# A change to a kernel

A Trainium2 kernel in Tile. Each change is traced through the code before it is run; then its result is given, and at the end why.

## The inputs

From the reference program:

~~~python
kernel_name = 'mk_seq_postln_d1_jaxref_r8_41ce86'
_drawn_inputs = setup_inputs
def setup_inputs(seed: int=0):
    np.random.seed(seed)
    _w = jnp.asarray
    def _L0_attn_setup():
        import jax, jax.numpy as jnp
        import numpy as np
        HEADS = 16
        DIM_HEAD = 64
        B, T, C = (4, 256, 128)
        def apply_rope(x):
            d = x.shape[-1]
            seq_len = x.shape[1]
            inv_freq = 1.0 / 10000.0 ** (jnp.arange(0, d, 2, dtype=jnp.float32) / d)
            pos = jnp.arange(seq_len, dtype=jnp.float32)
            ang = pos[:, None] * inv_freq[None, :]
            sin = jnp.sin(ang)[None]
            cos = jnp.cos(ang)[None]
            x1, x2 = (x[..., 0::2], x[..., 1::2])
            rot = jnp.stack([x1 * cos - x2 * sin, x1 * sin + x2 * cos], axis=-1)
            return rot.reshape(x.shape)
        key = jax.random.key(seed)
        ks = jax.random.split(key, 6)
        inner = HEADS * DIM_HEAD
        w = 0.02
        return {'x': jax.random.normal(ks[0], (B, T, C), dtype=jnp.float32), 'Wq': jax.random.normal(ks[1], (C, inner), dtype=jnp.float32) * w, 'Wk': jax.random.normal(ks[2], (C, inner), dtype=jnp.float32) * w, 'Wv': jax.random.normal(ks[3], (C, inner), dtype=jnp.float32) * w, 'Wo': jax.random.normal(ks[4], (inner, C), dtype=jnp.float32) * w, 'bo': jnp.zeros((C,), dtype=jnp.float32)}
    _L0_attn_in = _L0_attn_setup()
    def _L0_ffn_setup():
        import jax, jax.numpy as jnp
        import numpy as np
        B, S, H, E, K, I = (4, 256, 128, 8, 2, 512)
        GATE_EPS = 1e-06
        LN_EPS = 1e-05
        key = jax.random.key(seed)
        k0, k1, k2, k3 = jax.random.split(key, 4)
        x = jax.random.normal(k0, (B, S, H), jnp.float32)
        gate_w = jax.random.normal(k1, (E, H), jnp.float32) * np.float32(np.sqrt(2.0 / (H + E)))
        expert_bias = jnp.zeros((E,), jnp.float32)
        w_up = jax.random.normal(k2, (E, I, H), jnp.float32) * np.float32(np.sqrt(2.0 / (H + I)))
        w_down = jax.random.normal(k3, (E, H, I), jnp.float32) * np.float32(np.sqrt(2.0 / (H + I)))
        return {'x': x, 'gate_w': gate_w, 'expert_bias': expert_bias, 'w_up': w_up, 'w_down': w_down}
    _L0_ffn_in = _L0_ffn_setup()
    _d = {'L0_attn_x': _L0_attn_in['x'], 'L0_attn_Wq': _L0_attn_in['Wq'], 'L0_attn_Wk': _L0_attn_in['Wk'], 'L0_attn_Wv': _L0_attn_in['Wv'], 'L0_attn_Wo': _L0_attn_in['Wo'], 'L0_attn_bo': _L0_attn_in['bo'], 'L0_ffn_gate_w': _L0_ffn_in['gate_w'], 'L0_ffn_expert_bias': _L0_ffn_in['expert_bias'], 'L0_ffn_w_up': _L0_ffn_in['w_up'], 'L0_ffn_w_down': _L0_ffn_in['w_down']}
    _x0 = _d['L0_attn_x']
    _d['L0_attn_x'] = jax.random.normal(jax.random.fold_in(jax.random.key(seed), 1), (8, 512, 128), dtype=_x0.dtype)
    del _x0
    return _d
def setup_inputs(seed=0):
    import zlib
    import numpy as np
    out = dict(_drawn_inputs(seed))
    spreads = {'L0_attn_bo': (0.0, 0.1), 'L0_ffn_expert_bias': (0.0, 0.1)}
    factors = {'L0_attn_Wq': 8.0, 'L0_attn_Wk': 8.0}
    for name, (base, spread) in spreads.items():
        noise = np.random.default_rng([zlib.crc32(name.encode()), seed]).standard_normal(out[name].shape)
        drawn = base * np.exp(spread * noise) if base else spread * noise
        out[name] = jnp.asarray(drawn.astype(out[name].dtype))
    for name, factor in factors.items():
        out[name] = (out[name] * factor).astype(out[name].dtype)
    return out
~~~

## The kernel

This version passes the check below. Parts that the changes do not touch are left out, as marked.

~~~python
from contextlib import ExitStack
import numpy as np
import concourse.bass as bass
import concourse.tile as tile
from concourse import mybir
from concourse._compat import with_exitstack
from concourse.bass import IndirectOffsetOnAxis
from concourse.masks import make_identity
F32 = mybir.dt.float32
F16 = mybir.dt.float16
BF16 = mybir.dt.bfloat16
I32 = mybir.dt.int32
U32 = mybir.dt.uint32
AF = mybir.ActivationFunctionType
ALU = mybir.AluOpType
AX = mybir.AxisListType
P = 128
B, T, C = 8, 512, 128
NT = T // P
HEADS, HD = 16, 64
INNER = HEADS * HD
NPAIR = HEADS // 2
E, I, K = 8, 512, 2
NI = I // P
TOK = B * T
SX = 16.0
SW = 1024.0
SQ = 8.0
SO = 64.0
MS = 16.0
# ... lines 31 to 38 stand in the diff
    shape = list(ap.shape)
    shape.insert(axis, n)
    return ap.unsqueeze(axis).to_broadcast(shape)
@with_exitstack
def moe_transformer_kernel(ctx: ExitStack, tc: tile.TileContext, x, xT, wq, wk, wv, wo, bo, gwT, ebias, wuT, wdT, ropec, ropes, out, dbg=None):
    nc = tc.nc
    PS = bass.MemoryType.PSUM
    cpool = ctx.enter_context(tc.tile_pool(name="cpool", bufs=1))
    dpool = ctx.enter_context(tc.tile_pool(name="dpool", bufs=1, space=bass.MemoryType.DRAM))
    ident = cpool.tile([P, P], F32, tag="ident", name="ident")
    make_identity(nc, ident)
    cosT = cpool.tile([P, T], F32, tag="cosT", name="cosT")
    sinT = cpool.tile([P, T], F32, tag="sinT", name="sinT")
    nc.sync.dma_start(cosT, ropec)
    nc.sync.dma_start(sinT, ropes)
    cmask = cpool.tile([P, T], F32, tag="cmask", name="cmask")
    nc.gpsimd.memset(cmask, 0.0)
    nc.gpsimd.affine_select(
        cmask[:, T - P :], cmask[:, T - P :], pattern=[[-1, P]], compare_op=ALU.is_ge, fill=-1.0e30, base=0, channel_multiplier=1
    )
    triu = cpool.tile([P, P], BF16, tag="triu", name="triu")
    nc.gpsimd.memset(triu, 1.0)
    nc.gpsimd.affine_select(triu, triu, pattern=[[1, P]], compare_op=ALU.is_gt, fill=0.0, base=0, channel_multiplier=-1)
    ones16 = cpool.tile([P, P], BF16, tag="ones16", name="ones16")
    nc.gpsimd.memset(ones16, 1.0)
    iota8 = cpool.tile([P, E], F32, tag="iota8", name="iota8")
    nc.gpsimd.iota(iota8, pattern=[[1, E]], base=0, channel_multiplier=0, allow_small_or_imprecise_dtypes=True)
    toki = cpool.tile([P, B * NT], F32, tag="toki", name="toki")
    nc.gpsimd.iota(toki, pattern=[[P * K, B * NT]], base=0, channel_multiplier=K, allow_small_or_imprecise_dtypes=True)
    gw = cpool.tile([P, E], F32, tag="gw", name="gw")
    nc.sync.dma_start(gw, gwT)
    eb_b = cpool.tile([P, E], F32, tag="eb_b", name="eb_b")
    nc.sync.dma_start(eb_b, ebias.unsqueeze(0).to_broadcast([P, E]))
    wts = cpool.tile([P, B * NT, K], F32, tag="wts", name="wts")
    base = cpool.tile([P, E], F32, tag="base", name="base")
    nc.vector.memset(base, 0.0)
    Dbuf = dpool.tile([E * CAP, DW], F16, tag="Dbuf", name="Dbuf")
    Zbuf = dpool.tile([TOK * K + NTILE * P, C], F32, tag="Zbuf", name="Zbuf")
    W16 = dpool.tile([E, P, 4 * I], F16, tag="W16", name="W16")
    fill = cpool.tile([P, DW], F16, tag="fill", name="fill")
    nc.vector.memset(fill, 0.0)
    for e in range(E):
        nc.scalar.dma_start(Dbuf[e * CAP : e * CAP + P, :], fill)
    ident16 = cpool.tile([P, P], F16, tag="ident16", name="ident16")
    nc.vector.tensor_copy(ident16, ident)
    identb = cpool.tile([P, P], F16, tag="identb", name="identb")
    nc.vector.tensor_scalar_mul(identb, ident, BIG)
    dmask = cpool.tile([P, P], F16, tag="dmask", name="dmask")
    nc.gpsimd.memset(dmask, 0.0)
    nc.gpsimd.affine_select(dmask, dmask, pattern=[[1, P]], compare_op=ALU.is_ge, fill=-60000.0, base=0, channel_multiplier=-1)
    mhalf = cpool.tile([P, 4 * NT], F32, tag="mhalf", name="mhalf")
    nc.gpsimd.memset(mhalf, -0.5)
    X1 = dpool.tile([TOK, C], F32, tag="X1", name="X1")
    bo_b = cpool.tile([P, C], F32, tag="bo_b", name="bo_b")
    nc.sync.dma_start(bo_b, bo.unsqueeze(0).to_broadcast([P, C]))
    wqkv_h = cpool.tile([P, 3, INNER], F16, tag="wqkv_h", name="wqkv_h")
    wqkv_l = cpool.tile([P, 3, INNER], F16, tag="wqkv_l", name="wqkv_l")
    wo_h = cpool.tile([P, NPAIR, C], F16, tag="wo_h", name="wo_h")
    wo_l = cpool.tile([P, NPAIR, C], F16, tag="wo_l", name="wo_l")
    attn = ctx.enter_context(ExitStack())
    stage = attn.enter_context(tc.tile_pool(name="stage", bufs=2))
    p2 = attn.enter_context(tc.tile_pool(name="p2", bufs=2))
    psp = attn.enter_context(tc.tile_pool(name="psp", bufs=2, space=PS))
    def split(dst_h, dst_l, src, scale):
        nc.scalar.activation(dst_h, src, AF.Copy, scale=scale)
        nc.vector.scalar_tensor_tensor(dst_l, src, scale, dst_h, ALU.mult, ALU.subtract)
    for i, w in enumerate((wq, wk, wv)):
        for hf in range(2):
            cs = slice(hf * T, hf * T + T)
            st = stage.tile([P, T], F32, tag="st", name="st")
            nc.sync.dma_start(st, w[:, cs])
            split(wqkv_h[:, i, cs], wqkv_l[:, i, cs], st, SW)
    for hf in range(2):
# ... lines 112 to 272 stand in the diff
        for t in range(NT):
            nc.vector.bn_stats(st6[:, t], src[:, t])
            nc.vector.bn_aggr(mv[:, t], st6[:, t])
        rs = p2.tile([P, NT], F32, tag="rs" + tag, name="rs")
        ve = p2.tile([P, NT], F32, tag="ve" + tag, name="ve")
        nt = p2.tile([P, NT], F32, tag="nt" + tag, name="nt")
        nc.vector.tensor_scalar_add(ve, mv[:, :, 1], 1e-5)
        nc.gpsimd.tensor_tensor(rs, ve, mhalf[:, 0:NT], ALU.pow)
        nc.vector.tensor_tensor(nt, rs, rs, ALU.mult)
        nc.vector.scalar_tensor_tensor(nt, nt, -0.5, ve, ALU.mult, ALU.mult)
# ... lines 283 to 306 stand in the diff
        nc.sync.dma_start(st[:, 1], wdT[:, e].rearrange("p b c -> p (b c)"))
# ... lines 308 to 313 stand in the diff
        nc.vector.tensor_scalar_mul(D[:, :, 0:C], xb, SX)
        nc.vector.scalar_tensor_tensor(D[:, :, C : 2 * C], xb, SX, D[:, :, 0:C], ALU.mult, ALU.subtract)
        pt = psp.tile([P, NT, P], F32, tag="proj", name="pt")
        for t in range(NT):
# ... lines 318 to 328 stand in the diff
            nc.vector.max(m8[:, t], L[:, t])
            nc.vector.max_index(i8[:, t], m8[:, t], L[:, t])
# ... lines 331 to 336 stand in the diff
        nc.vector.tensor_tensor(den, ex[:, :, 0], ex[:, :, 1], ALU.add)
        nc.vector.scalar_tensor_tensor(den, z, 1e-6, den, ALU.mult, ALU.add)
        nc.vector.reciprocal(den, den)
        nc.vector.tensor_tensor(wts[:, b * NT : b * NT + NT], ex[:, :, 0:K], bc(den, 2, K), ALU.mult)
        ef = p2.tile([P, NT, K], F32, tag="ef", name="ef")
        nc.vector.tensor_copy(ef, i8[:, :, 0:K])
# ... lines 343 to 348 stand in the diff
        nc.vector.tensor_tensor(Cc, O[:, :, 0], O[:, :, 1], ALU.add)
        pk = psp.tile([P, NT + 1, E], F32, tag="proj", name="pk")
        for t in range(NT + 1):
            for t2 in range(t):
# ... lines 353 to 358 stand in the diff
        nc.vector.tensor_tensor(base, pk[:, NT], base, ALU.add)
        nc.vector.tensor_tensor(O, O, bc(rk, 2, K), ALU.mult)
        sl = p2.tile([P, NT, K], F32, tag="sl", name="sl")
        nc.vector.tensor_reduce(sl, O, AX.X, ALU.add)
        si = p2.tile([P, NT, K], I32, tag="si", name="si")
        nc.vector.tensor_copy(si, sl)
        for t in range(NT):
            for k in range(K):
                nc.gpsimd.indirect_dma_start(
# ... lines 368 to 390 stand in the diff
    mps = ctx.enter_context(tc.tile_pool(name="mps", bufs=2, space=PS))
    def tt(name, shape=(NTILE,), dt=F32):
        return tpool.tile([P, *shape], dt, tag=name, name=name)
    V = nc.vector
    i128 = tt("i128", (32 * (CAP // 4096) or CAP // P,))
    NB_ = CAP // P
    nc.gpsimd.iota(i128, pattern=[[P, NB_]], base=0, channel_multiplier=0, allow_small_or_imprecise_dtypes=True)
    jt, pj, dum = tt("jt"), tt("pj"), tt("dum")
    nc.gpsimd.iota(jt, pattern=[[1, NTILE]], base=0, channel_multiplier=0, allow_small_or_imprecise_dtypes=True)
    nc.gpsimd.iota(pj, pattern=[[0, NTILE]], base=0, channel_multiplier=1, allow_small_or_imprecise_dtypes=True)
    nc.gpsimd.iota(dum, pattern=[[P, NTILE]], base=TOK * K, channel_multiplier=1, allow_small_or_imprecise_dtypes=True)
    big = tt("big", (E, NB_))
    V.tensor_tensor(big, bc(base, 2, NB_), bc(i128, 1, E), ALU.is_gt)
    tl, ci, ce = tt("tl", (E,)), tt("ci", (E,)), tt("ce", (E,))
    V.tensor_reduce(tl, big, AX.X, ALU.add)
    V.tensor_copy(ci[:, 0:1], tl[:, 0:1])
    for e in range(1, E):
        V.tensor_tensor(ci[:, e : e + 1], ci[:, e - 1 : e], tl[:, e : e + 1], ALU.add)
    V.tensor_tensor(ce, ci, tl, ALU.subtract)
    lastt = tt("lastt", (1,))
    V.tensor_scalar_add(lastt, ci[:, E - 1 : E], -1.0)
    jj, over = tt("jj"), tt("over")
    V.tensor_scalar(jj, jt, lastt, None, ALU.min)
    V.tensor_scalar(over, jt, lastt, 1.0e6, ALU.is_gt, ALU.mult)
    G = tt("G", (NTILE, E))
    ex_, nj, cj = tt("ex_"), tt("nj"), tt("cj")
    V.tensor_tensor(G, bc(jj, 2, E), bc(ci, 1, NTILE), ALU.is_ge)
    V.tensor_reduce(ex_, G, AX.X, ALU.add)
    V.tensor_tensor(G, bc(ex_, 2, E), bc(iota8, 1, NTILE), ALU.is_equal)
    G2 = tt("G2", (NTILE, E))
    V.tensor_tensor(G2, G, bc(base, 1, NTILE), ALU.mult)
    V.tensor_reduce(nj, G2, AX.X, ALU.add)
    V.tensor_tensor(G2, G, bc(ce, 1, NTILE), ALU.mult)
    V.tensor_reduce(cj, G2, AX.X, ALU.add)
    thr, s0, r, val = tt("thr"), tt("s0"), tt("r"), tt("val")
    V.tensor_tensor(thr, jj, cj, ALU.subtract)
    V.tensor_scalar_mul(thr, thr, float(P))
    V.tensor_scalar_add(s0, nj, -float(P))
    V.tensor_tensor(s0, s0, thr, ALU.min)
    V.tensor_scalar_max(s0, s0, 0.0)
    V.tensor_tensor(r, s0, pj, ALU.add)
    V.tensor_tensor(thr, thr, over, ALU.add)
    V.tensor_tensor(thr, r, thr, ALU.is_ge)
    V.tensor_tensor(val, r, nj, ALU.is_lt)
    V.tensor_tensor(val, val, thr, ALU.mult)
    V.scalar_tensor_tensor(s0, ex_, float(CAP), s0, ALU.mult, ALU.add)
    ti = tt("ti", (NTILE, 2), I32)
    V.tensor_copy(ti[:, :, 0], s0)
    V.tensor_copy(ti[:, :, 1], ex_)
    SP = [mybir.EngineType.SP]
    why = "the table is built in range on the chip"
    for j in range(NTILE):
        row = nc.values_load(ti[0:1, j, 0:1], engines=SP, min_val=0, max_val=E * CAP - P, skip_runtime_bounds_check_because=why)
        ei = nc.values_load(ti[0:1, j, 1:2], engines=SP, min_val=0, max_val=E - 1, skip_runtime_bounds_check_because=why)
        Dt = mpool.tile([P, DW], F16, tag="Dt", name=f"Dt{j}")
        nc.sync.dma_start(Dt, Dbuf[bass.ds(row, P), :])
        w = mpool.tile([P, 2, 2, I], F16, tag="w", name=f"w{j}")
        nc.sync.dma_start(w.rearrange("p a b c -> p (a b c)"), W16[bass.ds(ei, 1)].rearrange("e p c -> p (e c)"))
        meta = Dt[:, 2 * C :].bitcast(F32)
        ia = mpool.tile([P, 1], F32, tag="ia", name="ia")
        ii = mpool.tile([P, 1], I32, tag="ii", name="ii")
        V.scalar_tensor_tensor(ia, meta[:, 1:2], ex_[:, j : j + 1], meta[:, 0:1], ALU.not_equal, ALU.add)
        V.scalar_tensor_tensor(ia, ia, dum[:, j : j + 1], val[:, j : j + 1], ALU.subtract, ALU.mult)
        V.tensor_tensor(ii, ia, dum[:, j : j + 1], ALU.add)
        pt = mps.tile([P, 2, P], F16, tag="pt", name="pt")
        for i in range(2):
            nc.tensor.transpose(pt[:, i], Dt[:, i * C : i * C + C], ident16)
        xt = mpool.tile([P, 2, P], F16, tag="xt", name="xt")
        V.tensor_copy(xt, pt)
        ph = mps.tile([P, NI, P], F32, tag="ph", name="ph")
        for ib in range(NI):
            bs = slice(ib * P, ib * P + P)
            nc.tensor.matmul(ph[:, ib], w[:, 0, 0, bs], xt[:, 0], start=True, stop=False)
            nc.tensor.matmul(ph[:, ib], w[:, 0, 0, bs], xt[:, 1], start=False, stop=False)
            nc.tensor.matmul(ph[:, ib], w[:, 0, 1, bs], xt[:, 0], start=False, stop=True)
        h = mpool.tile([P, NI, P], F32, tag="h", name="h")
        nc.scalar.activation(h, ph, AF.Gelu, scale=1.0 / (SX * SW))
        hh = mpool.tile([P, NI, P], F16, tag="hh", name="hh")
        hl = mpool.tile([P, NI, P], F16, tag="hl", name="hl")
        V.tensor_scalar_mul(hh, h, SH)
        V.scalar_tensor_tensor(hl, h, SH, hh, ALU.mult, ALU.subtract)
        py = mps.tile([P, C], F32, tag="py", name="py")
        for ib in range(NI):
            bs = slice(ib * P, ib * P + P)
            nc.tensor.matmul(py, hh[:, ib], w[:, 1, 0, bs], start=(ib == 0), stop=False)
            nc.tensor.matmul(py, hl[:, ib], w[:, 1, 0, bs], start=False, stop=False)
            nc.tensor.matmul(py, hh[:, ib], w[:, 1, 1, bs], start=False, stop=(ib == NI - 1))
        y = mpool.tile([P, C], F32, tag="y", name="y")
        nc.scalar.activation(y, py, AF.Copy, scale=1.0 / (SH * SW))
# ... lines 480 to 482 left out
    for b in range(B):
        z = mpool.tile([P, NT, K, C], F32, tag="zz", name=f"zz{b}")
        nc.sync.dma_start(z, Zbuf[b * T * K : (b + 1) * T * K, :].rearrange("(t p k) c -> p t k c", p=P, k=K))
        xb = mpool.tile([P, NT, C], F32, tag="xb", name=f"xb{b}")
        nc.sync.dma_start(xb, X1[b * T : b * T + T, :].rearrange("(t p) c -> p t c", p=P))
        m = mpool.tile([P, NT, C], F32, tag="m", name="m")
        f = mpool.tile([P, NT, C], F32, tag="f", name="f")
        for t in range(NT):
            g = b * NT + t
            V.tensor_scalar(m[:, t], z[:, t, 0], wts[:, g, 0:1], None, ALU.mult)
            V.scalar_tensor_tensor(m[:, t], z[:, t, 1], wts[:, g, 1:2], m[:, t], ALU.mult, ALU.add)
        layer_norm(f, m, "b", mpool)
        V.scalar_tensor_tensor(m, xb, 2.0, f, ALU.mult, ALU.add)
        layer_norm(f, m, "c", mpool)
        nc.sync.dma_start(out[b].rearrange("(t p) c -> p t c", p=P), f)
def rope_tables():
    inv = (1.0 / np.float32(10000.0) ** (np.arange(0, HD, 2, dtype=np.float32) / np.float32(HD))).astype(np.float32)
    ang = (np.arange(T, dtype=np.float32)[:, None] * inv[None, :]).astype(np.float32)
    s = np.float32(SQ / (SX * SW))
# ... lines 502 to 507 left out
_OUTS = [((B, T, C), 'float32')]
def layout(inputs):
# ... lines 510 to 512 left out
    return {
        'x': x,
        'xT': x.reshape(TOK, C).T,
# ... lines 516 to 522 left out
        'wuT': a['L0_ffn_w_up'].transpose(2, 0, 1).reshape(C, E * I),
        'wdT': a['L0_ffn_w_down'].transpose(0, 2, 1).reshape(E, NI, P, C).transpose(2, 0, 1, 3),
# ... lines 525 to 527 left out
def kernel(**inputs):
    import concourse.bacc as _bacc
    import concourse.tile as _tile
    from concourse import mybir as _mybir
    from concourse.bass_utils import run_bass_kernel_spmd as _run
    nc = _bacc.Bacc("TRN2", target_bir_lowering=False, num_devices=1)
    arrays, args = {}, []
    for name, a in layout(inputs).items():
        a = np.ascontiguousarray(a)
        arrays[f"in_{name}_dram"] = a
        args.append(nc.dram_tensor(f"in_{name}_dram", a.shape, _mybir.dt.from_np(a.dtype), kind="ExternalInput").ap())
    for i, (shape, dtype) in enumerate(_OUTS):
        dt = _mybir.dt.from_np(np.dtype(dtype))
        args.append(nc.dram_tensor(f"out_{i}_dram", shape, dt, kind="ExternalOutput").ap())
# ... lines 542 to 546 left out
~~~

## The check

Each version is built for the chip and then run in the instruction-level simulator with its race detector on. The run must end, and the outputs must be finite and agree with the reference within bounds. A version can fail by a data race, a semaphore race, a deadlock, NaN or inf, wrong values, a read of memory that it has not written, or a refusal by the build. The simulator fills memory that was never written with NaN and refuses most reads of bytes that still belong to an earlier tile. Tile gives a tile its slot at its first write; tiles of one tag take their slots in the order in which the code first writes them, while other ready work may be reordered; a deadlock over slots is found when the kernel is built. The race detector takes semaphore waits and drains, with what follows from them, as order. Queue order serves between TensorE's matmuls and transposes, except in the row-tile case below; on another engine it does not order a compute instruction's write after an earlier compute instruction's read, whatever the distance. It also counts as data races, when nothing orders them, two engines on one PSUM bank and 32-partition quadrant, reads included; two matmuls from different row tiles of one tiling mode into one bank and quadrant; and two Pool instructions in which different Q7 cores both read or both write the same 16 partitions, the cores being counted from each operand's start partition. A wait on an engine's compute instruction covers its earlier compute instructions. Most reads of SBUF or PSUM bytes last written under another tensor's name are refused, padding included.

## Change 1, to the kernel above

~~~diff
--- before.py
+++ after.py
@@ -31,8 +31,10 @@
 EXPC = 64.0
 BIG = 256.0
 VW = HD + 2
+QA, QB, KA, KB = range(4)
 SH = 16.0
 CAP = B * T
+DVE_BANKS = (4,)
 NTILE = TOK * K // P + E - 1
 DW = 2 * C + 4
 def bc(ap, axis, n):
@@ -112,161 +114,188 @@
         st = stage.tile([P, 4, C], F32, tag="st", name="st")
         nc.sync.dma_start(st, wo[hf * T : hf * T + T, :].rearrange("(p r) c -> r p c", r=P))
         split(wo_h[:, 4 * hf : 4 * hf + 4, :], wo_l[:, 4 * hf : 4 * hf + 4, :], st, SW)
-    NBUF = 3
-    QA, KA, QB, KB, VH, VL = [], [], [], [], [], []
-    for i in range(NBUF):
-        for lst, nm in ((QA, "QA"), (KA, "KA"), (QB, "QB"), (KB, "KB")):
-            lst.append(cpool.tile([P, 4, T], F16, tag=f"{nm}{i}", name=f"{nm}{i}"))
-        VH.append(cpool.tile([P, NT, 4, VW], F16, tag=f"VH{i}", name=f"VH{i}"))
-        VL.append(cpool.tile([P, NT, 4, HD], F16, tag=f"VL{i}", name=f"VL{i}"))
-        nc.gpsimd.memset(QB[i][HD:P], EXPC)
-        nc.gpsimd.memset(KB[i][HD:P], 0.0)
-        nc.gpsimd.memset(KB[i][HD : HD + 2], EXPC)
-        nc.gpsimd.memset(KB[i][HD : HD + 1], -MS)
+    NS, NV = 6, 5
+    ST, VH, VL = [], [], []
+    for i in range(NS):
+        S = cpool.tile([P, 2, 4, T], F16, tag=f"S{i}", name=f"S{i}")
+        ST.append(S)
+        nc.gpsimd.memset(S[HD:P, :, QB], EXPC)
+        nc.gpsimd.memset(S[HD:P, :, KB], 0.0)
+        nc.gpsimd.memset(S[HD : HD + 2, :, KB], EXPC)
+        nc.gpsimd.memset(S[HD : HD + 1, :, KB], -MS)
+    for i in range(NV):
+        VH.append(cpool.tile([P, NT, 2, VW], F16, tag=f"VH{i}", name=f"VH{i}"))
+        VL.append(cpool.tile([P, NT, 2, HD], F16, tag=f"VL{i}", name=f"VL{i}"))
         nc.gpsimd.memset(VH[i][:, :, :, HD:], 1.0)
     xs = {}
     def load_x(b):
         st = stage.tile([P, T], F32, tag="st", name="st")
         nc.sync.dma_start(st, xT[:, b * T : b * T + T])
+        xr = p2.tile([P, NT, C], F32, tag="xr", name=f"xr{b}")
+        nc.sync.dma_start(xr, x[b].rearrange("(t p) c -> p t c", p=P))
         xh = p2.tile([P, T], F16, tag="xh", name=f"xh{b}")
         xl = p2.tile([P, T], F16, tag="xl", name=f"xl{b}")
         split(xh, xl, st, SX)
-        xr = p2.tile([P, NT, C], F32, tag="xr", name=f"xr{b}")
-        nc.sync.dma_start(xr, x[b].rearrange("(t p) c -> p t c", p=P))
+        yield
         nc.gpsimd.tensor_tensor(xr, xr, bc(bo_b, 1, NT), ALU.add)
         xs[b] = (xh, xl, xr)
-    def stage_proj(u):
-        b, qd = divmod(u, 4)
+    def stage_proj(p):
+        b, pr = divmod(p, NPAIR)
         xh, xl, _ = xs[b]
-        s = u % NBUF
-        A, Bh = slice(0, 4, 2), slice(1, 4, 2)
-        L, H = slice(0, HD), slice(HD, P)
+        cs = slice(pr * P, pr * P + P)
+        qf = p2.tile([P, 2, T], F32, tag="qf", name=f"qf{p}")
+        qs = p2.tile([P, 2, T], F32, tag="qs", name=f"qs{p}")
+        t1 = p2.tile([P, 2, T], F32, tag="t1", name=f"t1{p}", bufs=3)
         for t in range(2):
-            qf = p2.tile([P, 2, T], F32, tag="qf", name=f"qf{u}_{t}")
-            qs = p2.tile([P, 2, T], F32, tag="qs", name=f"qs{u}_{t}")
-            t1 = p2.tile([P, 2, T], F32, tag="t1", name=f"t1{u}_{t}")
-            for j in range(2):
-                cs = slice((2 * qd + j) * P, (2 * qd + j) * P + P)
-                ps = psp.tile([P, T], F32, tag="proj", name="ps")
-                nc.tensor.matmul(ps, wqkv_h[:, t, cs], xh, start=True, stop=False)
-                nc.tensor.matmul(ps, wqkv_h[:, t, cs], xl, start=False, stop=False)
-                nc.tensor.matmul(ps, wqkv_l[:, t, cs], xh, start=False, stop=True)
-                nc.scalar.copy(qf[:, j], ps)
-                nc.vector.tensor_tensor(t1[:, j], ps, cosT, ALU.mult)
-            for r in range(2):
-                nc.sync.dma_start(qs[r:P:2], qf[1 - r : P : 2])
-            sb = sinT[:, None, :].to_broadcast([P, 2, T])
-            nc.vector.tensor_tensor(qs, qs, sb, ALU.mult)
-            nc.gpsimd.tensor_tensor(t1, t1, qs, ALU.add)
-            hi = p2.tile([P, 2, T], F16, tag="hi", name=f"hi{u}_{t}")
-            lo = p2.tile([P, 2, T], F16, tag="lo", name=f"lo{u}_{t}")
-            nc.scalar.copy(hi, t1)
-            nc.vector.tensor_tensor(lo, t1, hi, ALU.subtract)
-            if t == 0:
-                nc.sync.dma_start(QA[s][L, A], hi[L])
-                nc.sync.dma_start(QA[s][H, A], lo[L])
-                nc.sync.dma_start(QA[s][L, Bh], hi[H])
-                nc.sync.dma_start(QA[s][H, Bh], lo[H])
-                nc.sync.dma_start(QB[s][L, A], hi[L])
-                nc.sync.dma_start(QB[s][L, Bh], hi[H])
-            else:
-                nc.sync.dma_start(KA[s][L, A], hi[L])
-                nc.sync.dma_start(KA[s][H, A], hi[L])
-                nc.sync.dma_start(KA[s][L, Bh], hi[H])
-                nc.sync.dma_start(KA[s][H, Bh], hi[H])
-                nc.sync.dma_start(KB[s][L, A], lo[L])
-                nc.sync.dma_start(KB[s][L, Bh], lo[H])
-        cs = slice(qd * 4 * HD, (qd + 1) * 4 * HD)
-        for tp in range(2):
-            ps = psp.tile([P, 2, 4 * HD], F32, tag="proj", name="ps")
-            for i in range(2):
-                ts = slice((2 * tp + i) * P, (2 * tp + i) * P + P)
-                nc.tensor.matmul(ps[:, i], xh[:, ts], wqkv_h[:, 2, cs], start=True, stop=False)
-                nc.tensor.matmul(ps[:, i], xl[:, ts], wqkv_h[:, 2, cs], start=False, stop=False)
-                nc.tensor.matmul(ps[:, i], xh[:, ts], wqkv_l[:, 2, cs], start=False, stop=True)
-            tt = slice(2 * tp, 2 * tp + 2)
-            vv = ps.rearrange("p t (h d) -> p (t h) d", d=HD)
-            vh = VH[s][:, tt].rearrange("p t h d -> p (t h) d")[:, :, 0:HD]
-            vl = VL[s][:, tt].rearrange("p t h d -> p (t h) d")
-            nc.scalar.activation(vh, vv, AF.Copy, scale=SO / (SX * SW))
-            nc.vector.scalar_tensor_tensor(vl, vv, SO / (SX * SW), vh, ALU.mult, ALU.subtract)
-    def stage_max(u):
-        s = u % NBUF
-        M = p2.tile([P, NT, 4], F32, tag="M", name=f"M{u}")
-        for h in range(4):
-            for qt in range(NT):
+            ps = psp.tile([P, T], F32, tag="proj", name="ps")
+            nc.tensor.matmul(ps, wqkv_h[:, t, cs], xh, start=True, stop=False)
+            nc.tensor.matmul(ps, wqkv_h[:, t, cs], xl, start=False, stop=False)
+            nc.tensor.matmul(ps, wqkv_l[:, t, cs], xh, start=False, stop=True)
+            nc.scalar.copy(qf[:, t], ps)
+            nc.vector.tensor_tensor(t1[:, t], ps, cosT, ALU.mult)
+            yield
+            yield
+        for r in range(2):
+            nc.sync.dma_start(qs[r:P:2], qf[1 - r : P : 2])
+        yield
+        nc.vector.tensor_tensor(qs, qs, bc(sinT, 1, 2), ALU.mult)
+        yield
+        nc.gpsimd.tensor_tensor(t1, t1, qs, ALU.add)
+        yield
+        yield
+        yield
+        yield
+        X = p2.tile([P, 4, T], F16, tag="X", name=f"X{p}")
+        nc.scalar.copy(X[:, 1:3], t1)
+        yield
+        nc.vector.tensor_tensor(X[:, 0:4:3], t1, X[:, 1:3], ALU.subtract)
+        yield
+        S = ST[p % NS]
+        for h in range(2):
+            hs = slice(h * HD, h * HD + HD)
+            nc.sync.dma_start(S[0:HD, h], X[hs])
+            nc.sync.dma_start(S[HD:P, h, 0:4:2], X[hs, 1:3])
+        yield
+    def stage_v(p):
+        b, pr = divmod(p, NPAIR)
+        xh, xl, _ = xs[b]
+        cs = slice(pr * P, pr * P + P)
+        ps = psp.tile([P, NT, P], F32, tag="proj", name="ps")
+        for t in range(NT):
+            ts = slice(t * P, t * P + P)
+            nc.tensor.matmul(ps[:, t], xh[:, ts], wqkv_h[:, 2, cs], start=True, stop=False)
+            nc.tensor.matmul(ps[:, t], xh[:, ts], wqkv_l[:, 2, cs], start=False, stop=False)
+            nc.tensor.matmul(ps[:, t], xl[:, ts], wqkv_h[:, 2, cs], start=False, stop=True)
+            if t == 1:
+                yield
+        vv = ps.rearrange("p t (h d) -> p (t h) d", d=HD)
+        vh = VH[p % NV].rearrange("p t h d -> p (t h) d")[:, :, 0:HD]
+        vl = VL[p % NV].rearrange("p t h d -> p (t h) d")
+        nc.scalar.activation(vh, vv, AF.Copy, scale=SO / (SX * SW))
+        nc.vector.scalar_tensor_tensor(vl, vv, SO / (SX * SW), vh, ALU.mult, ALU.subtract)
+        yield
+    def stage_max(p):
+        S = ST[p % NS]
+        M = p2.tile([P, 2, NT], F32, tag="M", name=f"M{p}")
+        i = 0
+        for qt in (3, 2, 1, 0):
+            for a in range(2):
                 n = (qt + 1) * P
                 ps = psp.tile([P, T], F32, tag="smax", name="smax")
-                nc.tensor.matmul(ps[:, :n], QA[s][:, h, qt * P : qt * P + P], KA[s][:, h, :n], start=True, stop=True)
+                nc.tensor.matmul(ps[:, :n], S[:, a, QA, qt * P : qt * P + P], S[:, a, KA, :n], start=True, stop=True)
                 scr = p2.tile([P, T], BF16, tag="scr", name="scr")
                 nc.vector.tensor_tensor_reduce(
                     out=scr[:, :n], in0=ps[:, :n], in1=cmask[:, T - n :], scale=1.0, scalar=-1.0e30,
-                    op0=ALU.add, op1=ALU.max, accum_out=M[:, qt, h : h + 1],
+                    op0=ALU.add, op1=ALU.max, accum_out=M[:, a, qt : qt + 1],
                 )
-        pt = psp.tile([4, T], F32, tag="smax", name="smaxT")
-        for qt in range(NT):
-            nc.tensor.transpose(pt[:, qt * P : qt * P + P], M[:, qt, :], ident)
-        MT = p2.tile([4, T], F16, tag="MT", name=f"MT{u}")
-        nc.scalar.activation(MT, pt, AF.Copy, scale=1.0 / MS)
-        nc.sync.dma_start(QB[s][HD : HD + 1, :, :], MT)
-    oT = {}
-    def stage_attn(u):
-        b, qd = divmod(u, 4)
-        s = u % NBUF
-        if qd == 0:
-            oT[b] = []
-        for j in range(2):
-            pair = 2 * qd + j
-            Ph = p2.tile([P, 5, T], F16, tag="Ph", name=f"Ph{u}_{j}")
-            Pl = p2.tile([P, 5, T], F16, tag="Pl", name=f"Pl{u}_{j}")
-            banks = [[(0, 0, 0)], [(1, 0, 0)], [(0, 1, 0), (0, 3, 384)], [(1, 1, 0), (1, 3, 384)], [(0, 2, 0), (1, 2, 256)]]
-            loc = {}
-            for bk, regs in enumerate(banks):
-                ps = psp.tile([P, T], F32, tag="st", name="st")
-                for a, kt, off in regs:
-                    h = 2 * j + a
-                    n = T - kt * P
-                    ks = slice(kt * P, kt * P + P)
-                    nc.tensor.matmul(ps[:, off : off + n], KA[s][:, h, ks], QA[s][:, h, kt * P :], start=True, stop=False)
-                    nc.tensor.matmul(ps[:, off : off + n], KB[s][:, h, ks], QB[s][:, h, kt * P :], start=False, stop=False)
-                    nc.tensor.matmul(ps[:, off : off + P], identb, dmask, start=False, stop=True)
-                    loc[a, kt] = (bk, off)
-                P32 = p2.tile([P, T], F32, tag="P32", name="P32", bufs=3)
-                nc.scalar.activation(P32, ps, AF.Exp, scale=0.125 / (SQ * SQ))
-                nc.scalar.activation(Ph[:, bk], ps, AF.Exp, scale=0.125 / (SQ * SQ))
-                eng = nc.vector if bk == 0 else nc.gpsimd
-                eng.tensor_tensor(Pl[:, bk], P32, Ph[:, bk], ALU.subtract)
-            o = p2.tile([P, NT, 2 * HD], F32, tag="o", name="o")
-            for qp in range(2):
-                po = psp.tile([P, 2, 2, VW], F32, tag="po", name="po")
-                for i in range(2):
-                    qt = 2 * qp + i
-                    for a in range(2):
-                        h = 2 * j + a
-                        for kt in range(qt + 1):
-                            bk, off = loc[a, kt]
-                            c0 = off + (qt - kt) * P
-                            ph = Ph[:, bk, c0 : c0 + P]
-                            pl = Pl[:, bk, c0 : c0 + P]
-                            nc.tensor.matmul(po[:, i, a], ph, VH[s][:, kt, h], start=(kt == 0), stop=False)
-                            nc.tensor.matmul(po[:, i, a, 0:HD], ph, VL[s][:, kt, h], start=False, stop=False)
-                            nc.tensor.matmul(po[:, i, a], pl, VH[s][:, kt, h], start=False, stop=(kt == qt))
-                rec = p2.tile([P, 4, 1], F32, tag="rec", name="rec")
-                pv = po.rearrange("p i a d -> p (i a) d")
-                nc.vector.reciprocal(rec, pv[:, :, HD : HD + 1])
-                ov = o[:, 2 * qp : 2 * qp + 2].rearrange("p i (a d) -> p (i a) d", d=HD)
-                nc.vector.tensor_tensor(ov, pv[:, :, 0:HD], rec.to_broadcast([P, 4, HD]), ALU.mult)
-            oh = p2.tile([P, NT, 2 * HD], F16, tag="oh", name="oh")
-            ol = p2.tile([P, NT, 2 * HD], F16, tag="ol", name="ol")
-            nc.scalar.copy(oh, o)
-            nc.vector.tensor_tensor(ol, o, oh, ALU.subtract)
-            pt = psp.tile([P, 2, T], F16, tag="proj", name="pt")
-            for w, src in enumerate((oh, ol)):
-                for t in range(NT):
-                    nc.tensor.transpose(pt[:, w, t * P : t * P + P], src[:, t], ident16)
-            ot = p2.tile([P, 2, T], F16, tag="oT", name=f"oT{b}_{pair}", bufs=10)
-            nc.scalar.copy(ot, pt)
-            oT[b].append(ot)
+                i += 1
+                if i in (1, 3, 5):
+                    yield
+        yield
+        M16 = p2.tile([P, 2 * NT], F16, tag="M16", name=f"M16{p}")
+        nc.vector.tensor_scalar_mul(M16, M.rearrange("p a t -> p (a t)"), 1.0 / MS)
+        yield
+        pt = psp.tile([2 * NT, P], F16, tag="smax", name="smaxT")
+        nc.tensor.transpose(pt, M16, ident16)
+        MT = p2.tile([2 * NT, P], F16, tag="MT", name=f"MT{p}")
+        nc.scalar.copy(MT, pt)
+        yield
+        nc.sync.dma_start(S[HD : HD + 1, :, QB, :], MT)
+        yield
+    BANKS = [[(0, 0, 0)], [(1, 0, 0)], [(0, 1, 0), (0, 3, 384)], [(1, 1, 0), (1, 3, 384)], [(0, 2, 0), (1, 2, 256)]]
+    LOC = {(a, kt): (bk, off) for bk, regs in enumerate(BANKS) for a, kt, off in regs}
+    PB = {}
+    def stage_scores(p):
+        S = ST[p % NS]
+        Ph = p2.tile([P, 5, T], F16, tag="Ph", name=f"Ph{p}")
+        Pl = p2.tile([P, 5, T], F16, tag="Pl", name=f"Pl{p}")
+        PB[p] = (Ph, Pl)
+        for bk, regs in enumerate(BANKS):
+            ps = psp.tile([P, T], F32, tag="st", name="st")
+            for a, kt, off in regs:
+                n = T - kt * P
+                ks = slice(kt * P, kt * P + P)
+                nc.tensor.matmul(ps[:, off : off + n], S[:, a, KA, ks], S[:, a, QA, kt * P :], start=True, stop=False)
+                nc.tensor.matmul(ps[:, off : off + n], S[:, a, KB, ks], S[:, a, QB, kt * P :], start=False, stop=False)
+                nc.tensor.matmul(ps[:, off : off + P], identb, dmask, start=False, stop=True)
+            P32 = p2.tile([P, T], F32, tag="P32", name="P32", bufs=4)
+            nc.scalar.activation(P32, ps, AF.Exp, scale=0.125 / (SQ * SQ))
+            nc.scalar.activation(Ph[:, bk], ps, AF.Exp, scale=0.125 / (SQ * SQ))
+            eng = nc.vector if bk in DVE_BANKS else nc.gpsimd
+            eng.tensor_tensor(Pl[:, bk], P32, Ph[:, bk], ALU.subtract)
+            yield
+    OB = {}
+    def stage_av(p):
+        Ph, Pl = PB.pop(p)
+        vh, vl = VH[p % NV], VL[p % NV]
+        o = p2.tile([P, NT, 2 * HD], F32, tag="o", name=f"o{p}")
+        OB[p] = o
+        yield
+        for qp in range(2):
+            po = psp.tile([P, 2, 2, VW], F32, tag="po", name="po", bufs=1)
+            for i in range(2):
+                qt = 2 * qp + i
+                for a in range(2):
+                    for kt in range(qt + 1):
+                        bk, off = LOC[a, kt]
+                        c0 = off + (qt - kt) * P
+                        ph = Ph[:, bk, c0 : c0 + P]
+                        pl = Pl[:, bk, c0 : c0 + P]
+                        nc.tensor.matmul(po[:, i, a], ph, vh[:, kt, a], start=(kt == 0), stop=False)
+                        nc.tensor.matmul(po[:, i, a, 0:HD], ph, vl[:, kt, a], start=False, stop=False)
+                        nc.tensor.matmul(po[:, i, a], pl, vh[:, kt, a], start=False, stop=(kt == qt))
+                if qp == 1 and i == 0:
+                    yield
+            rec = p2.tile([P, 4, 1], F32, tag="rec", name="rec")
+            pv = po.rearrange("p i a d -> p (i a) d")
+            nc.vector.reciprocal(rec, pv[:, :, HD : HD + 1])
+            ov = o[:, 2 * qp : 2 * qp + 2].rearrange("p i (a d) -> p (i a) d", d=HD)
+            nc.vector.tensor_tensor(ov, pv[:, :, 0:HD], rec.to_broadcast([P, 4, HD]), ALU.mult)
+            yield
+        yield
+    PY = {}
+    def stage_wo(p):
+        b, pr = divmod(p, NPAIR)
+        o = OB.pop(p)
+        yield
+        pt = psp.tile([P, T], F32, tag="proj", name="pt")
+        for t in range(NT):
+            nc.tensor.transpose(pt[:, t * P : t * P + P], o[:, t], ident)
+        yield
+        ot = p2.tile([P, 2, T], F16, tag="oT", name=f"oT{p}")
+        nc.scalar.copy(ot[:, 0], pt)
+        nc.vector.tensor_tensor(ot[:, 1], pt, ot[:, 0], ALU.subtract)
+        yield
+        yield
+        if pr == 0:
+            PY[b] = psp.tile([P, NT, C], F32, tag="py", name=f"py{b}", bufs=1)
+        py = PY[b]
+        for t in range(NT):
+            ts = slice(t * P, t * P + P)
+            nc.tensor.matmul(py[:, t], ot[:, 0, ts], wo_h[:, pr], start=(pr == 0), stop=False, skip_group_check=True)
+            nc.tensor.matmul(py[:, t], ot[:, 0, ts], wo_l[:, pr], start=False, stop=False, skip_group_check=True)
+            nc.tensor.matmul(py[:, t], ot[:, 1, ts], wo_h[:, pr], start=False, stop=(pr == NPAIR - 1), skip_group_check=True)
+        yield
     def layer_norm(dst, src, tag, p2=p2):
         st6 = p2.tile([P, NT, 6], F32, tag="st6" + tag, name="st6")
         mv = p2.tile([P, NT, 2], F32, tag="mv" + tag, name="mv")
@@ -283,24 +312,18 @@
         nc.vector.scalar_tensor_tensor(rs, nt, 1.5, rs, ALU.add, ALU.mult)
         for t in range(NT):
             nc.vector.tensor_scalar(dst[:, t], src[:, t], mv[:, t, 0:1], rs[:, t : t + 1], ALU.subtract, ALU.mult)
-    def stage_out(b):
-        ots = oT.pop(b)
-        xr = xs.pop(b)[2]
-        y = xr
-        py = psp.tile([P, NT, C], F32, tag="proj", name="py")
-        for t in range(NT):
-            ts = slice(t * P, t * P + P)
-            for pr in range(NPAIR):
-                nc.tensor.matmul(py[:, t], ots[pr][:, 0, ts], wo_h[:, pr], start=(pr == 0), stop=False)
-                nc.tensor.matmul(py[:, t], ots[pr][:, 1, ts], wo_h[:, pr], start=False, stop=False)
-                nc.tensor.matmul(py[:, t], ots[pr][:, 0, ts], wo_l[:, pr], start=False, stop=(pr == NPAIR - 1))
-        nc.vector.scalar_tensor_tensor(y, py, 1.0 / (SO * SW), xr, ALU.mult, ALU.add)
+    def stage_post(b):
+        py = PY.pop(b)
+        y = xs.pop(b)[2]
+        nc.vector.scalar_tensor_tensor(y, py, 1.0 / (SO * SW), y, ALU.mult, ALU.add)
+        yield
         xb = p2.tile([P, NT, C], F32, tag="xb", name=f"xb{b}")
         layer_norm(xb, y, "a")
         nc.sync.dma_start(X1[b * T : b * T + T, :].rearrange("(t p) c -> p t c", p=P), xb)
         if dbg is not None:
             nc.sync.dma_start(dbg[b].rearrange("(t p) c -> p t c", p=P), xb)
-        return xb
+        yield
+        yield from stage_route(b, xb)
     def expert_weights(e):
         st = stage.tile([P, 2, I], F32, tag="ew", name="ew", bufs=1)
         nc.sync.dma_start(st[:, 0], wuT[:, e * I : e * I + I])
@@ -308,6 +331,7 @@
         w16 = stage.tile([P, 2, 2, I], F16, tag="w16", name="w16", bufs=1)
         for i in range(2):
             split(w16[:, i, 0], w16[:, i, 1], st[:, i], SW)
+            yield
         nc.sync.dma_start(W16[e], w16.rearrange("p a b c -> p (a b c)"))
     def stage_route(b, xb):
         D = p2.tile([P, NT, DW], F16, tag="D", name=f"D{b}")
@@ -318,11 +342,13 @@
             nc.tensor.transpose(pt[:, t], xb[:, t], ident)
         xt = p2.tile([P, NT, P], F32, tag="o", name="xt")
         nc.scalar.copy(xt, pt)
+        yield
         pl = psp.tile([P, NT, E], F32, tag="proj", name="pl")
         for t in range(NT):
             nc.tensor.matmul(pl[:, t], xt[:, t], gw, start=True, stop=True)
         L = p2.tile([P, NT, E], F32, tag="L", name="L")
         nc.vector.tensor_tensor(L, pl, bc(eb_b, 1, NT), ALU.add)
+        yield
         m8 = p2.tile([P, NT, 8], F32, tag="m8", name="m8")
         i8 = p2.tile([P, NT, 8], U32, tag="i8", name="i8")
         for t in range(NT):
@@ -331,6 +357,7 @@
         ex = p2.tile([P, NT, E], F32, tag="ex", name="ex")
         nc.vector.tensor_tensor(ex, m8, m8[:, :, 0:1].to_broadcast([P, NT, E]), ALU.subtract)
         nc.scalar.activation(ex, ex, AF.Exp)
+        yield
         z = p2.tile([P, NT], F32, tag="z", name="z")
         nc.vector.tensor_reduce(z, ex, AX.X, ALU.add)
         den = p2.tile([P, NT], F32, tag="den", name="den")
@@ -343,6 +370,7 @@
         meta = D[:, :, 2 * C :].bitcast(F32)
         nc.vector.tensor_copy(meta[:, :, 0], toki[:, b * NT : b * NT + NT])
         nc.vector.tensor_copy(meta[:, :, 1], ef[:, :, 0])
+        yield
         O = p2.tile([P, NT, K, E], F32, tag="O", name="O")
         nc.vector.tensor_tensor(O, iota8[:, None, None, :].to_broadcast([P, NT, K, E]), bc(ef, 3, E), ALU.is_equal)
         Cc = p2.tile([P, NT, E], BF16, tag="Cc", name="Cc")
@@ -353,6 +381,7 @@
                 nc.tensor.matmul(pk[:, t], ones16, Cc[:, t2], start=(t2 == 0), stop=(t == NT and t2 == NT - 1))
             if t < NT:
                 nc.tensor.matmul(pk[:, t], triu, Cc[:, t], start=(t == 0), stop=True)
+        yield
         rk = p2.tile([P, NT, E], F32, tag="rk", name="rk")
         nc.vector.tensor_tensor(rk, pk[:, 0:NT], bc(base, 1, NT), ALU.add)
         nc.vector.scalar_tensor_tensor(rk, bc(iota8, 1, NT), float(CAP), rk, ALU.mult, ALU.add)
@@ -368,23 +397,35 @@
                     out=Dbuf[:, :], out_offset=IndirectOffsetOnAxis(ap=si[:, t, k : k + 1].bitcast(U32), axis=0),
                     in_=D[:, t, :], in_offset=None,
                 )
-    NU = 4 * B
-    load_x(0)
-    for u in range(NU + 2):
-        if u < NU:
-            if u % 4 == 2 and u // 4 + 1 < B:
-                load_x(u // 4 + 1)
-            stage_proj(u)
-        if u % 2 == 1 and u // 2 < E:
-            expert_weights(u // 2)
-        if 0 <= u - 1 < NU:
-            stage_max(u - 1)
-        if u - 2 >= 0:
-            stage_attn(u - 2)
-            if (u - 2) % 4 == 3:
-                stage_route((u - 2) // 4, stage_out((u - 2) // 4))
-    for e in range(NU // 2, E):
-        expert_weights(e)
+                yield
+    NP = B * NPAIR
+    todo = []
+    live = []
+    for _ in load_x(0):
+        pass
+    ORDER = (stage_scores, stage_av, stage_max, stage_proj, stage_wo, stage_v)
+    LAG = {stage_proj: -6, stage_max: -2, stage_v: -1, stage_scores: 0, stage_av: 1, stage_wo: 2}
+    with tc.manual_schedule():
+        for s in range(-6, NP + 3):
+            q = s + 6
+            if q % NPAIR == 2 and q // NPAIR + 1 < B:
+                todo.append(load_x(q // NPAIR + 1))
+            if q >= 0 and q % 5 == 3 and q // 5 < E:
+                todo.append(expert_weights(q // 5))
+            if s - 3 >= 0 and (s - 3) % NPAIR == NPAIR - 1:
+                todo.append(stage_post((s - 3) // NPAIR))
+            for fn in ORDER:
+                p = s - LAG[fn]
+                if 0 <= p < NP:
+                    live.append((ORDER.index(fn), fn(p)))
+            live.sort(key=lambda t: t[0])
+            for _ in range(5):
+                live = [t for t in live if next(t[1], "end") != "end"]
+                if todo and next(todo[0], "end") == "end":
+                    todo.pop(0)
+        for g in todo:
+            for _ in g:
+                pass
     attn.close()
     mpool = ctx.enter_context(tc.tile_pool(name="mpool", bufs=3))
     tpool = ctx.enter_context(tc.tile_pool(name="tpool", bufs=1))
~~~

### Trace

1. The hunks, in order.
- Constants: `QA..KB` become indices 0..3, and `DVE_BANKS` is added.
- Buffers: `S{i}` [P,2,4,T] F16 ×6 replaces QA/KA/QB/KB ×3. VH/VL become ×5 with two heads each.
- `load_x`: the xr DMA moves earlier and a yield is added.
- `stage_proj`: one pair at a time, with tags qf, qs, t1 (3), X. `stage_v` is split out on tag proj.
- `stage_max`: M, M16, smaxT as F16 [8,128], MT.
- `stage_scores`/`stage_av`: tag st, P32 (4), Ph/Pl, po with bufs=1, o.
- `stage_wo`: pt, oT, and a `py` bank (bufs=1) that stays open over 8 pairs.
- `stage_post`, `expert_weights` and `stage_route`: yields added.
- Driver: round-robin generators under `tc.manual_schedule()`.

2. Space. PSUM banks are proj 2, smax 2, st 2, po 1 and py 1, so 8 of 8. `py` is 4·128·4 = 2048 bytes, exactly one bank. The proj tiles (pk 160 B, pt 2 KiB, ps 2 KiB) take one bank each. In SBUF, S costs 6·8192 = 49152 B and VH/VL cost 5·(1056+1024) = 10400 B, together 59552 B. The old set cost 3·(16384+2112+2048) = 61632 B. Tag oT falls from 10 to 2 slots, and oh/ol go. No growth problem.

3. Does the new layout hold the same operands? `X[:, 1:3]` = hi of t1, so X1 = q hi and X2 = k hi. `X[:, 0:4:3]` = lo, so X0 = q lo and X3 = k lo. `S[0:HD, h] <- X[hs]` gives QA = q lo, QB = q hi, KA = k hi, KB = k lo. `S[HD:P, h, 0:4:2] <- X[hs, 1:3]` gives upper QA = q hi and upper KA = k hi. QA·KA is then (lo+hi)·k hi, and QB·KB adds q hi·k lo plus the bias rows. The memsets fill the upper QB and KB, so every byte has a writer. Closed.

4. The maximum. M is [P,2,NT], flattened a-major to 8 columns. The transpose gives rows (a,t), and the DMA puts 8·128 = 1024 elements into `S[HD:HD+1, :, QB, :]` = [1,2,512] in the same order. Row 64 of KB is -MS and MT is M/MS, so the product is -M, as intended. The transpose is F16 in and F16 out with 128 columns, even and unit step, so the paired words land properly. Closed.

5. Within-bank groups in scores and AV. In `stage_scores` each region runs start, accumulate, stop before the next region's start. Bank 2: (0,1,0) uses columns 0..383 and finishes before (0,3,384) starts. A later start clears bits but not data, and nothing is added to the earlier columns afterwards. In `po`, each (i,a) group also ends before the next begins. Closed by loop order.

6. The long-lived `py`. The lines are `py = PY[b]`, then for t in 0..3 `start=(pr == 0)` on the first matmul, `start=False` on the rest, with `skip_group_check=True`. All four regions `py[:, t]` are 128 fp32 columns of one 2 KiB bank over all four quadrants. Is each t sum kept from pr=0 to pr=7? By hand:
- pr=0, t=0: start clears the bank's bits and writes columns 0..127, whose bits are set. Two more matmuls add.
- pr=0, t=1: start again. The Trainium skill (PSUM page) states that a first_mm matmul clears the bits of the whole 2 KiB bank on the quadrants written, whichever bytes it writes. The bits of columns 0..127 are now clear; their data stay.
- t=2 and t=3 do likewise. After pr=0 only columns 384..511 have set bits.
- pr=1, t=0: `start=False` on `ot[:, 0, ts]`, `wo_h[:, 1]` meets clear bits and overwrites. The pr=0 sum of columns 0..127 is lost. The next two matmuls add. The same holds for t=1 and t=2; t=3 adds properly.
- pr=4 and pr=7: all bits are set, so accumulation is correct.
So three of four token tiles lose heads 0 and 1 in every batch. The old `stage_out` ran pr inside t, so each region ended before the next start. The pages' same rule says that interleaved groups in one bank and quadrant cannot each use first_mm, and that no error is raised. `skip_group_check=True` changes nothing in the bits.

7. Size of the loss. V has spread about 0.02·√128 ≈ 0.23. A pair's 128 inner terms through Wo at 0.02 give up to about 0.05 on a unit residual, largest in early tokens. That is finite and far above the hi/lo split's precision. It also moves the gate logits, so some tokens reach other experts. Values differ beyond a bound meant for this kernel.

8. Slots in the driver. load_x(k+1) joins at q = 8k+2, so load_x(2) comes at s=4. stage_post(0) joins at s-3=7, so s=10. Tag xr has 2 slots, and xr0 is read by `y = xs.pop(b)[2]` in stage_post(0). xr2 is traced before xr0's last reader. Likewise xh2 (s=4) precedes stage_v(7) at s=6, the last reader of xh0. Is that a deadlock? If `manual_schedule` fixes each queue in traced order, the SP DMA of xr2 would stand ahead of the MT DMA of max(7) at s=5, which post(0) needs: a cycle. If ready work may pass, proj(16), the first user of x2, is traced at s=10 and nothing before needs it, so the allocation merely waits. The meaning of `manual_schedule` is not printed, so this stays open as a possible deadlock.

9. Other slots. The proj generator takes 14 steps. t1 of p is last read at step 12 and t1 of p+3 starts at step 15: three slots suffice. S of p is written around s=p-4 and read by scores at s=p, while p+6 rewrites it around s=p+2: six suffice. VH of p is written at s=p-1 and read by av at s=p+1, while p+5 writes at s=p+4: five suffice. o of p is written from s=p+1 and transposed at s=p+2, second round. Route's xt shares tag o; with an empty todo it comes at the third round, after that read. Closed.

10. `py` reuse. py(0) is read by post(0) at s=10, first round, and wo(8) starts py(1) at s=10, fourth next. `todo` runs after the live generators, but the evacuation is in round one, before that. Closed when todo is not backed up; a post takes about 16 of each 40 steps.

11. Engines. Pool instructions touch no PSUM (xr, t1 and Pl, among others). The PSUM reads in wo are ScalarE, then VectorE dependent on `ot[:, 0]`, so they are ordered. No fault.

12. Weighing. The zero-region loss in step 6 is certain on any schedule that completes: three tiles of four drop pair 0. The xr/xh lifetime of step 8 would end the build earlier only if traced order is rigid, which the printed lines do not establish. The forecast is finite but wrong output, with a deadlock as the main alternative.

Verdict before the run: it gives wrong values (chance of passing: 6 in 100).

### Result

The version deadlocked.

~~~text
DeadlockException: Deadlock detected!
Tile xr2_1292 (needed by I-1293, InstDMACopy from kernel.py::135) is waiting for a slot of tag 'xr' of pool 'p2' (bufs=2); all of that tag's slots are held by xr0_209, xr1_268.
Tile xh2_1294 (needed by I-1296, InstActivation from kernel.py::105) is waiting for a slot of tag 'xh' of pool 'p2' (bufs=2); all of that tag's slots are held by xh0_211, xh1_270.
Tile po_1364 (needed by I-1365, InstMatmult from kernel.py::264) is waiting for a slot of tag 'po' (without tag= or offset=, a tile's tag is its name) of pool 'psp' (bufs=1); all of that tag's slots are held by po_1306.
If the tiles on a line above must be live at the same time, raise bufs= for their tag or give some of them another tag.
  line 583, in kernel: with _tile.TileContext(nc) as tc:
~~~

## Trying a fix

Step 8: `xr2` waits on `xr0` and `xr1`, `xh2` on `xh0` and `xh1`, before their traced readers; `po_1364` is downstream. Three slots suit xr, xh, xl. `pk` repeats the slip across its `yield`: `proj` then needs three slots. Step 6's `py` start needs mending too.

~~~diff
--- before.py
+++ after.py
@@ -132,8 +132,8 @@
         st = stage.tile([P, T], F32, tag="st", name="st")
         nc.sync.dma_start(st, xT[:, b * T : b * T + T])
-        xr = p2.tile([P, NT, C], F32, tag="xr", name=f"xr{b}")
+        xr = p2.tile([P, NT, C], F32, tag="xr", name=f"xr{b}", bufs=3)
         nc.sync.dma_start(xr, x[b].rearrange("(t p) c -> p t c", p=P))
-        xh = p2.tile([P, T], F16, tag="xh", name=f"xh{b}")
-        xl = p2.tile([P, T], F16, tag="xl", name=f"xl{b}")
+        xh = p2.tile([P, T], F16, tag="xh", name=f"xh{b}", bufs=3)
+        xl = p2.tile([P, T], F16, tag="xl", name=f"xl{b}", bufs=3)
         split(xh, xl, st, SX)
         yield
@@ -293,5 +293,5 @@
         for t in range(NT):
             ts = slice(t * P, t * P + P)
-            nc.tensor.matmul(py[:, t], ot[:, 0, ts], wo_h[:, pr], start=(pr == 0), stop=False, skip_group_check=True)
+            nc.tensor.matmul(py[:, t], ot[:, 0, ts], wo_h[:, pr], start=(pr == 0 and t == 0), stop=False, skip_group_check=True)
             nc.tensor.matmul(py[:, t], ot[:, 0, ts], wo_l[:, pr], start=False, stop=False, skip_group_check=True)
             nc.tensor.matmul(py[:, t], ot[:, 1, ts], wo_h[:, pr], start=False, stop=(pr == NPAIR - 1), skip_group_check=True)
@@ -382,5 +382,4 @@
             if t < NT:
                 nc.tensor.matmul(pk[:, t], triu, Cc[:, t], start=(t == 0), stop=True)
-        yield
         rk = p2.tile([P, NT, E], F32, tag="rk", name="rk")
         nc.vector.tensor_tensor(rk, pk[:, 0:NT], bc(base, 1, NT), ALU.add)
~~~

`load_x(3)` now reuses batch 0's slots after `stage_post(0)`; 4096 more bytes replace part of what oT freed. At s=11, `pk` allocated in round two would have stood beside wo's `pt` when proj asked for `ps`; reading it at once leaves two `proj` tiles at most. One start clears the `py` bank's bits, so later regions first overwrite, then add. Left-out lines and the simulator's treatment of the single start remain risks, smaller than the repaired faults. Chance of passing: 82 in 100.

The patched version was refused by the build.

~~~text
ValueError: Unable to balance aps with more than 3 dims for APs S0_162 and MT0_387 with shapes [1, 2, 4, 128] and [8, 1, 1, 128]; aps [[4096, 1], [2048, 2], [128, 4], [1, 128]] and [[128, 8], [1, 1], [1, 1], [1, 128]]
  Generated at kernel.py:223
  line 582, in kernel: with _tile.TileContext(nc) as tc:
~~~

### A second try, on top of the first

The run shows the first fault gone: no deadlock is reported, and another fault that it hid now shows. The message concerns the copy `nc.sync.dma_start(S[HD : HD + 1, :, QB, :], MT)`, which the change introduced. `S0` gives one partition, 2 heads at a step of 2048 elements, and 512 columns; `MT0` gives 8 partitions of 128. Matching them cuts 512 into 4 rows of 128, so `S0` needs [1, 2, 4, 128]. The head step of 2048 is not 4 times 128, so the 2 and the 4 cannot merge, and 4 dims exceed 3. The old copy matched [1, 4, 512] with `[4, T]` and fitted. The repair must keep the a-major order with 3 dims a copy: one copy per head, each [1, 4, 128] from 4 rows of `MT`. The other printed copies into `S` have at most 3 dims.

~~~diff
--- before.py
+++ after.py
@@ -221,5 +221,6 @@
         nc.scalar.copy(MT, pt)
         yield
-        nc.sync.dma_start(S[HD : HD + 1, :, QB, :], MT)
+        for a in range(2):
+            nc.sync.dma_start(S[HD : HD + 1, a, QB, :].rearrange("p (t c) -> p t c", c=P), MT[a * NT : a * NT + NT])
         yield
     BANKS = [[(0, 0, 0)], [(1, 0, 0)], [(0, 1, 0), (0, 3, 384)], [(1, 1, 0), (1, 3, 384)], [(0, 2, 0), (1, 2, 256)]]
~~~

Each copy has dims 1, 4, 128 against 4, 128, the pattern of the old accepted copy, and both stay in one step of `stage_max`, so no slot count changes. Rows 0..3 hold head 0 and rows 4..7 head 1, so the values reach the same columns. Both copies are traced before `stage_scores` reads them. What remains is whatever the refusal hid: values, above all the single start of `py`, and races, none of which has yet been run. Chance of passing: 84 in 100.

The patched version passed the check.

The run confirms the slot repair and the split copy together; it was not run on a chip. The patch cures the fault. It costs one `yield` in `stage_route`, 4096 more bytes and a second copy per pair for `MT`. The removed `yield` and the single start of `py` were in both tries, so no run tested either alone. The passing run shows that the version is right with both, not that either was needed. No further place to mend shows in the printed code.

## Why change 1 failed

In a traced order kept by hand, a tile's first write is safe after the last traced use of the tile whose slot it takes. Placed earlier, it deadlocks when that use, or something that the use needs, queues behind the wait. That each engine keeps its order under `tc.manual_schedule()` is what the messages support; its definition is not printed. The first kernel had no `tc.manual_schedule()`, and its `load_x(2)` came at u=6, after xh0's last reader at u=3 and xr0's at u=5.

The second run showed a separate fault: a copy whose two sides balance to more than 3 dims is refused. The first kernel's copy of the maxima stayed within that.

By the same slot rule, `pk` held across a `yield` needs a third `proj` slot; the straight-line `stage_route` had no foreign tile between its writes and reads. The `py` start falls under the zero-region rule of step 6. Neither was isolated by a run.

On a chip. The build stops while the instructions are being ordered, so no program exists and nothing reaches a chip.

The trace in hindsight. Step 8 found the right tiles, trip numbers and a cycle, then left it open: "nothing before needs it, so the allocation merely waits". It followed only the sync queue, although xh2 also blocks ScalarE, and VectorE and TensorE behind it. Comparing with the first kernel would have shown that its loads followed the last readers.

Step 12 ranked the `py` fault first, though a build deadlock is met before any value exists. Step 6 follows the zero-region rule of the Trainium skill's PSUM page, but no run shows the loss: the patched version starts the bank once, and no run tried it otherwise.

Step 2 counted the `proj` banks but not how many tiles of the tag live across rounds, so it missed `pk`. Step 4 checked the order of the 1024 elements and wrote "Closed" without counting the copy's dims; the second run refused it there.

Small miscounts: in step 8 the MT copy of max(7) is traced at s=6, not s=5; in step 10 `py` is first written in the fifth round of `stage_wo`, not the fourth; in step 9 `t1` of p+3 begins at step 16, not 15.

To carry over. When a change fixes the traced order by hand, compare, for each tile in a rotating tag, the round of its first write with the round of the last read of the tile whose slot it takes, and follow what queues behind it on every engine. For a reshaped copy, count the dims after both sides are balanced, not only the elements.
